# A change to a kernel

A Trainium2 kernel in raw Bass. Each change is traced through the code before it is run; then its result is given, and at the end why.

## The inputs

From the reference program:

~~~python
kernel_name = 'mk_perceiver_d1_seqx_r4_0eb1a5'
~~~

The reference program's inputs, by name, type and shape:

~~~text
x: float32 [1, 256, 256]
ctx_2048: float32 [1, 4096, 512]
mask_BxS2_if0: int32 [1, 4096]
L0_xattn_W_in: float32 [256, 256]
L0_xattn_b_in: float32 [256]
L0_xattn_g_res: float32 [256]
L0_xattn_g_init: float32 [512]
L0_attn_ln1_g: float32 [256]
L0_attn_ln1_b: float32 [256]
L0_attn_ln2_g: float32 [256]
L0_attn_ln2_b: float32 [256]
L0_attn_rms_in_w: float32 [256]
L0_attn_Wq: float32 [256, 256]
L0_attn_Wk: float32 [256, 256]
L0_attn_Wv: float32 [256, 512]
L0_attn_conv_q_w: float32 [256, 4]
L0_attn_conv_k_w: float32 [256, 4]
L0_attn_conv_v_w: float32 [512, 4]
L0_attn_Wa: float32 [256, 4]
L0_attn_dt_bias: float32 [4]
L0_attn_A_log: float32 [4]
L0_attn_Wb: float32 [256, 4]
L0_attn_Wg: float32 [256, 512]
L0_attn_o_norm_w: float32 [128]
L0_attn_Wo: float32 [512, 256]
L0_attn_W2: float32 [256, 256]
L0_attn_b2: float32 [256]
L0_ffn_Wr: float32 [256, 8]
L0_ffn_Wi: float32 [8, 256, 256]
L0_ffn_Wo: float32 [8, 256, 256]
~~~

## The kernel

This version passes the check below. Parts that the changes do not touch are left out, as marked.

~~~python
import concourse.bass as bass
from concourse import mybir
from contextlib import ExitStack
import numpy as np
T, D, P = 256, 256, 128
H, KD, VD, TAPS = 4, 64, 128, 4
E, LENS, CTXD = 8, 4096, 512
NBLK = T // P
LCOL = LENS // P
LN_EPS, RMS_EPS, QK_EPS = 1e-5, 1e-5, 1e-6
QC, KC, VC, GC, ABC, WCOLS = 0, 256, 512, 1024, 1536, 1544
LEVELS = (2, 4, 8, 16, 32)
ATANH = (1 / 15, 1 / 13, 1 / 11, 1 / 9, 1 / 7, 1 / 5, 1 / 3)
CONST = {}
_at = 0
for _name, _width in (("reset", 3 * LCOL), ("tri_lt", P), ("ident", P), ("iota16", 16), ("scol", 2),
                      ("mask_d", 16), ("mask_lt", 16), ("idxdesc", E), ("headones", 2),
                      ("decay", 3 * P), ("tri_le", P), ("tri_gt", P),
                      ("levels", 64 * (1 + len(LEVELS))), ("ident64", 64)):
    CONST[_name] = (_at, _at + _width)
    _at += _width
NFIRST = CONST["decay"][0]
NCONST = _at
G_RES, RMS_W, O_W, CONV, NCOLS = 0, 2, 4, 5, 5 + 8 * TAPS
R_GINIT, R_LN1G, R_LN1B, R_LN2G, R_LN2B, R_DTB, R_ALOG, NROWS = 0, 256, 512, 768, 1024, 1280, 1284, 1288
def shape_constants():
    c = np.zeros((P, NCONST), np.float32)
    def put(name, a):
        c[:a.shape[0], CONST[name][0]:CONST[name][1]] = a
    i = np.arange(P)
    put("ident", np.eye(P))
    put("tri_le", i[:, None] <= i[None])
    put("tri_gt", i[:, None] > i[None])
    put("tri_lt", i[:, None] < i[None])
    a, b = -np.expm1(-0.001), np.exp(-0.001)
    t = np.arange(T)
    lag = t[None, :] - t[:, None]
    L = np.where(lag >= 0, b * a ** np.maximum(lag, 0), 0.0)
    put("decay", np.concatenate([L[:P, :P], L[:P, P:], L[P:, P:]], 1))
    j = np.arange(64)
    masks = []
    for m in (1,) + LEVELS:
        up = (j[:, None] // m + 1 == j[None] // m) & (j[:, None] // m % 2 == 0)
        masks.append(np.tile(-up.astype(np.float32), (2, 1)))
    put("levels", np.concatenate(masks, 1))
    put("ident64", np.tile(np.eye(64), (2, 1)))
    put("headones", i[:, None] // KD == np.arange(2)[None])
    put("scol", i[:, None] + 1 + P * np.arange(2)[None])
    put("iota16", np.tile(np.arange(16), (P, 1)))
    put("idxdesc", np.tile(np.arange(E, 0, -1), (P, 1)))
    put("mask_d", np.eye(16))
    put("mask_lt", np.arange(16)[:, None] < np.arange(16)[None])
    put("reset", np.tile((np.arange(3 * LCOL) % LCOL != 0), (P, 1)))
    return c
def program(nc, A_x, A_ctx, A_lens, A_consts, A_cols, A_rows, A_brow, A_win, A_wcat, A_wo, A_w2, A_wr, A_wit, A_fwo, out):
    f32, bf16, i32 = mybir.dt.float32, mybir.dt.bfloat16, mybir.dt.int32
    ALU, ACT, AX = mybir.AluOpType, mybir.ActivationFunctionType, mybir.AxisListType
    ctx = ExitStack()
    with ctx:
        def sb(name, shape, dt=f32):
            return ctx.enter_context(nc.sbuf_tensor(name, shape, dt))
        def sem(name):
            return ctx.enter_context(nc.semaphore(name))
        x_in = sb("x_in", [P, NBLK, D])
        ctx_in = sb("ctx_in", [P, NBLK, CTXD])
        lens_in = sb("lens_in", [P, LCOL], i32)
        consts = sb("consts", [P, NCONST])
        cols = sb("cols", [P, NCOLS])
        rows = sb("rows", [P, NROWS])
        brow = sb("brow", [1, 2, D])
        win = sb("win", [P, 2, D])
        wcat = sb("wcat", [P, 2, WCOLS])
        wo = sb("wo", [P, H, D])
        w2 = sb("w2", [P, 2, D])
        wr = sb("wr", [P, 2, E])
        wit = sb("wit", [P, E, 2, D])
        fwo = sb("fwo", [P, E, 2, D])
        ones = sb("ones", [P, P])
        eps = sb("eps", [P, 3])
        warm = sb("warm", [P, 1])
        def C(name, parts=P):
            return consts[0:parts, CONST[name][0]:CONST[name][1]]
        ident = C("ident")
        def level_mask(i, r=slice(0, P)):
            at = CONST["levels"][0] + 64 * i
            return consts[r, at:at + 64].unsqueeze(1).broadcast_to([r.stop - r.start, H, 64])
# ... lines 87 to 91 left out
        xT = sb("xT", [P, 2, T])
# ... lines 93 to 108 left out
        lo2 = sb("lo2", [P, LCOL], i32)
        tf = sb("tf", [P, 5, LCOL])
        pos = sb("pos", [P, LCOL], i32)
        pos_hi = sb("pos_hi", [P, LCOL], i32)
        pos_lo = sb("pos_lo", [P, LCOL], i32)
        oh_hi = sb("oh_hi", [P, LCOL, 16], bf16)
        oh_lo = sb("oh_lo", [P, LCOL, 16], bf16)
        bound = sb("bound", [16, 16])
        bscan = sb("bscan", [16, 16])
        prer = sb("prer", [16, 16, 16])
        cumr = sb("cumr", [16, 16, 16])
        gT = sb("gT", [P, 2, T])
        x1 = sb("x1", [P, NBLK, D])
        st1 = sb("st1", [P, NBLK, 6])
        mv1 = sb("mv1", [P, NBLK, 2])
        sd1 = sb("sd1", [P, 2, NBLK])
        rs1 = sb("rs1", [P, 2, NBLK])
        y = sb("y", [P, NBLK, D])
        z0 = sb("z0", [P, NBLK, D])
        z = sb("z", [P, NBLK, D])
        zss = sb("zss", [P, NBLK])
        zsd = sb("zsd", [P, NBLK])
        zrs = sb("zrs", [P, NBLK])
        hh = xn
        hT = sb("hT", [P, 2, T])
# ... lines 134 to 161 left out
        X = sb("X", [P, NBLK, H, 64])
        XT = sb("XT", [P, NBLK, H, 64])
        U = sb("U", [P, NBLK, H, 64])
        U128 = sb("U128", [64, NBLK, H, 64])
        XTF = sb("XTF", [P, NBLK, H, P])
        vp = sb("vp", [P, NBLK, H, VD])
        F = sb("F", [P, NBLK, H, VD])
# ... lines 169 to 189 left out
        st3 = sb("st3", [P, NBLK, 6])
        mv3 = sb("mv3", [P, NBLK, 2])
        ve3 = sb("ve3", [P, NBLK])
        rs3 = sb("rs3", [P, NBLK])
        minus_half = sb("minus_half", [P, 1])
        x3 = xn
        x3T = hT
        lmax = sb("lmax", [P, NBLK])
        lsh = sb("lsh", [P, NBLK, E])
        pe_ = sb("pe_", [P, NBLK, E])
        psum_ = sb("psum_", [P, NBLK])
        prec = sb("prec", [P, NBLK])
        top = sb("top", [P, 2, NBLK])
        eqm = sb("eqm", [P, 2, NBLK, E])
        scr = sb("scr", [P, 2, NBLK, E])
        first = sb("first", [P, 2, NBLK])
        hot = sb("hot", [P, 2, NBLK, E])
        rest = sb("rest", [P, NBLK, E])
        both = sb("both", [P, NBLK, E])
        wgt0 = sb("wgt0", [P, NBLK, E])
        wgt = sb("wgt", [P, NBLK, E])
        acc = cs
        B = [ctx.enter_context(nc.psum_tensor(f"B{i}", [P, 512], f32)) for i in range(8)]
        names = """ld_x ld_ctx ld_lens ld_consts ld_cols ld_rows ld_brow ld_win ld_wcat ld_wo ld_w2 ld_wr st_out
            ones_set eps_set var_a xn_ready cs_ready limbs_summed onehots_ready bounds_ready onehot_t dep_ready
            x1_copied y_ready z0_ready var_1 z_ready hh_ready xT0 xT1 hT0 hT1 ctx_ss sd_ctx sd_a sd_b sd_z z_ss x_turned dep_done
            limb_offsets bound_counts cum_rows x1_done hh_turned ab_done gate_done ea_ready exp_a expA_ready
            decay_mm decay_exp masked_e ksq_ready kse_ready ksr_ready qsq_ready kk_done at_ready a_turned ats_ready
            x_base0 x_base1 xt_base0 xt_base1 u_done u_ready x_done x_ready xt_ready xt64_done xt64_ready u128_done u128_ready
            xt128_done xt128_ready xtf_diag v_turned vp_ready qk_done pt_ready qe_ready f_done r_done r_ready
            o_done osq_ready oms_ready sd_o og_ready og_turned ogt_ready enc_done base_ready var_2 sd_2 h2_ready
            h2_turned h2t0 h2t1 w2_done gelu_ready x2_ready var_3 rs_3 x3_ready x3_turned x3t0 x3t1 logits_done
            lsh_ready pe_ready moe_done moe_used wp_done wp_ready dve_step pool_step conv_pool conv_q
            f_ready0 f_ready1 g_masked0 g_masked1 g_ready gate_mm k0_done k1_done kss_done ld_first pool_set
            q0_done q1_done qss_done silu_k silu_q silu_v v01_done v23_done v_copied tap_last0 tap_last1 tap_last2
            tap_last3 conv_k""".split()
        S = {n: sem(n) for n in names}
        ld_moe = [sem(f"ld_moe{i}") for i in range(4)]
# ... lines 228 to 233 left out
        EARLY = 3
        wp_bank = (B[6], B[7], B[6], B[5], B[4], B[6], B[4], B[5])
        UB, XB = (B[1], B[6]), (B[7], B[0])
# ... lines 237 to 244 left out
        sum_bank = (B[1], B[6])
        moe_bank = (B[1], B[6], B[2], B[3])
        @block.sync
        def _(sp_):
            sp_.dma_start(x_in[:], A_x.rearrange("(b p) d -> p b d", p=P)).then_inc(S["ld_x"], 16)
            sp_.dma_start(consts[:, 0:NFIRST], A_consts[:, 0:NFIRST]).then_inc(S["ld_first"], 16)
            sp_.dma_start(ctx_in[:], A_ctx.rearrange("(b p) d -> p b d", p=P)).then_inc(S["ld_ctx"], 16)
            sp_.dma_start(win[:], A_win).then_inc(S["ld_win"], 16)
            sp_.dma_start(wit[:, 0:2], A_wit[:, 0:2]).then_inc(ld_moe[0], 16)
            sp_.dma_start(fwo[:, 0:2], A_fwo[:, 0:2]).then_inc(ld_moe[0], 16)
            sp_.dma_start(wcat[:], A_wcat).then_inc(S["ld_wcat"], 16)
            for i in range(1, 4):
                sp_.dma_start(wit[:, 2 * i:2 * i + 2], A_wit[:, 2 * i:2 * i + 2]).then_inc(ld_moe[i], 16)
                sp_.dma_start(fwo[:, 2 * i:2 * i + 2], A_fwo[:, 2 * i:2 * i + 2]).then_inc(ld_moe[i], 16)
            sp_.dma_start(wo[:], A_wo).then_inc(S["ld_wo"], 16)
            sp_.dma_start(w2[:], A_w2).then_inc(S["ld_w2"], 16)
            sp_.dma_start(wr[:], A_wr).then_inc(S["ld_wr"], 16)
            for b in range(NBLK):
                sp_.wait_ge(S["moe_used"], E * (b + 1))
                sp_.dma_start(out[b * P:(b + 1) * P, :], acc[:, b]).then_inc(S["st_out"], 16)
            sp_.wait_ge(S["st_out"], 16 * NBLK)
        @block.gpsimd
        def _(pool):
            n = [0]
            def link(ins):
                ins.then_inc(S["pool_step"], 1)
                n[0] += 1
                pool.wait_ge(S["pool_step"], n[0])
            pool.memset(eps[:, 0:1], RMS_EPS)
            pool.memset(eps[:, 1:2], LN_EPS * LN_EPS)
            pool.memset(eps[:, 2:3], QK_EPS).then_inc(S["eps_set"], 1)
            pool.memset(ones[:], 1.0).then_inc(S["ones_set"], 1)
            pool.memset(minus_half[:], -0.5)
            link(pool.memset(half[:], 0.5))
            for b in range(NBLK):
                pool.memset(XTF[64:P, b, :, 0:64], 0.0).then_inc(S["pool_set"], 1)
                pool.wait_ge(S["pool_set"], b + 1)
            for i in range(2):
                pool.wait_ge(S["silu_k"], i + 1)
                pool.tensor_tensor(ksq[:, i], sv[:, 2 + i], sv[:, 2 + i], ALU.mult).then_inc(S["ksq_ready"], 1)
            pool.wait_ge(S["ld_consts"], 16)
            pool.wait_ge(S["g_ready"], 1)
            pool.tensor_tensor(gM[:, 1], C("tri_le").unsqueeze(1).broadcast_to([P, H, P]),
                               g[:, 1].unsqueeze(2).broadcast_to([P, H, P]), ALU.mult).then_inc(S["g_masked1"], 1)
            def convolve(tile, i):
                for lag in range(TAPS):
                    c = CONV + TAPS * tile + TAPS - 1 - lag
                    o = cv[:, tile] if lag == 0 else vtap[:, lag - 1, lag:T]
                    mul = pool.tensor_scalar(o, vraw[:, i, 0:T - lag], cols[:, c:c + 1], 0.0, ALU.mult, ALU.add)
                    link(mul)
                    if lag == 0:
                        continue
                    add = pool.tensor_tensor(cv[:, tile, lag:T], cv[:, tile, lag:T], o, ALU.add)
                    if lag < TAPS - 1:
                        link(add)
                add.then_inc(S["conv_pool"], 1)
            pool.wait_ge(S["at_ready"], 4)
            for i in range(2):
                r = slice(64 * i, 64 * i + 64)
                link(pool.tensor_tensor(U[r, 0], AT1[r, :, r], level_mask(0, r), ALU.mult))
            pool.tensor_tensor(XT[:, 0], U[:, 0], C("ident64").unsqueeze(1).broadcast_to([P, H, 64]), ALU.add)\
                .then_inc(S["xt_base0"], 1)
            pool.wait_ge(S["v_copied"], 1)
            convolve(6, 0)
            pool.wait_ge(S["conv_pool"], 1)
            convolve(7, 1)
            pool.wait_ge(S["kse_ready"], 1)
            pool.tensor_tensor(ksr[:], kse[:], half[:], ALU.pow).then_inc(S["ksr_ready"], 1)
            for b in range(NBLK):
                pool.wait_ge(S["at_ready"], 4 * (b + 1))
                e = E1[:, :, 0:P] if b == 0 else E2[:]
                pool.tensor_tensor(e, e, C("tri_le").unsqueeze(1).broadcast_to([P, H, P]), ALU.mult)\
                    .then_inc(S["masked_e"], 1)
            pool.wait_ge(S["v_copied"], 2)
            pool.wait_ge(S["conv_pool"], 2)
            convolve(4, 0)
            pool.wait_ge(S["conv_pool"], 3)
            convolve(5, 1)
            for b in range(NBLK):
                pool.wait_ge(S["var_3"], b + 1)
                link(pool.tensor_tensor(ve3[:, b:b + 1], mv3[:, b, 1:2], eps[:, 0:1], ALU.add))
                pool.tensor_tensor(rs3[:, b:b + 1], ve3[:, b:b + 1], minus_half[:], ALU.pow).then_inc(S["rs_3"], 1)
        @block.scalar
        def _(act):
            act.dma_start(lens_in[:], A_lens.rearrange("(p c) -> p c", p=P)).then_inc(S["ld_lens"], 16)
            act.dma_start(cols[:], A_cols).then_inc(S["ld_cols"], 16)
            act.dma_start(brow[:], A_brow).then_inc(S["ld_brow"], 16)
            act.dma_start(consts[:, NFIRST:], A_consts[:, NFIRST:]).then_inc(S["ld_consts"], 16)
            act.dma_start(rows[:], A_rows.partition_broadcast(P)).then_inc(S["ld_rows"], 16)
            def evac_wp(e):
                act.wait_ge(S["wp_done"], e + 1)
                act.activation(wp[:, :, e], wp_bank[e][:].rearrange("p (m d) -> p m d", m=2), ACT.Copy)\
                    .then_inc(S["wp_ready"], 1)
            act.wait_ge(S["eps_set"], 1)
            act.activation(warm[:], eps[:, 0:1], ACT.Sqrt)
            act.wait_ge(S["var_a"], 1)
            act.activation(sd[:], mv[:, :, 1], ACT.Sqrt, scale=1.0 + RMS_EPS, bias=eps[:, 1:2]).then_inc(S["sd_a"], 1)
            act.wait_ge(S["ld_ctx"], 16)
            act.activation(sqj[:], ctx_in[:, 0], ACT.Square, accum_out=css[:, 0:1]).then_inc(S["ctx_ss"], 1)
            act.activation(sqj2[:], ctx_in[:, 1], ACT.Square, accum_out=css[:, 1:2]).then_inc(S["ctx_ss"], 1)
            act.wait_ge(S["ctx_ss"], 2)
            act.activation(csd[:], css[:], ACT.Sqrt, scale=1.0 / CTXD, bias=eps[:, 0:1]).then_inc(S["sd_ctx"], 1)
            act.wait_ge(S["x_turned"], 2)
            act.wait_ge(S["ld_cols"], 16)
            act.activation(xT[:, 1], B[1][:, 0:T], ACT.Copy, scale=cols[:, G_RES + 1:G_RES + 2]).then_inc(S["xT1"], 1)
            act.wait_ge(S["var_1"], 1)
            act.activation(sd1[:, 0], mv1[:, :, 1], ACT.Sqrt, bias=eps[:, 0:1]).then_inc(S["sd_b"], 1)
            act.activation(sd1[:, 1], mv1[:, :, 1], ACT.Sqrt, scale=1.0 + LN_EPS, bias=eps[:, 1:2]).then_inc(S["sd_b"], 1)
            evac_wp(0)
            for b in range(NBLK):
                act.wait_ge(S["z_ready"], b + 1)
                act.activation((sqj if b == 0 else sqj2)[:, 0:D], z[:, b], ACT.Square, accum_out=zss[:, b:b + 1])\
                    .then_inc(S["z_ss"], 1)
            act.wait_ge(S["z_ss"], 2)
            act.activation(zsd[:], zss[:], ACT.Sqrt, scale=1.0 / D, bias=eps[:, 2:3]).then_inc(S["sd_z"], 1)
            for b in range(NBLK):
                act.wait_ge(S["z0_ready"], b + 1)
                act.activation(x1[:, b], B[3 + b][:, 0:D], ACT.Copy).then_inc(S["x1_copied"], 1)
            act.wait_ge(S["hh_turned"], 2)
            act.activation(hT[:, 1], B[1][:, 0:T], ACT.Copy, scale=cols[:, RMS_W + 1:RMS_W + 2]).then_inc(S["hT1"], 1)
            evac_wp(1)
            evac_wp(2)
            act.wait_ge(S["ld_rows"], 16)
            act.activation(expA[:], rows[:, R_ALOG:R_ALOG + H], ACT.Exp).then_inc(S["expA_ready"], 1)
            def last_tap(tile, done):
                act.wait_ge(S[done], 1)
                at = tile_at.get(tile, 0)
                act.activation(cv[:, tile], tile_bank[tile][:, at:at + T], ACT.Copy,
                               scale=cols[:, CONV + TAPS * tile + 3:CONV + TAPS * tile + 4]).then_inc(S[f"tap_last{tile}"], 1)
            def silu(tile, conv, done):
                act.wait_ge(S[conv[0]], conv[1])
                act.activation(sv[:, tile], cv[:, tile], ACT.Silu).then_inc(S[done], 1)
            act.wait_ge(S["ea_ready"], 1)
            act.activation(ex[:], ea[:], ACT.Exp).then_inc(S["exp_a"], 1)
            last_tap(2, "k0_done")
            last_tap(3, "k1_done")
            def silu_gate(b):
                act.wait_ge(S["gate_mm"], b + 1)
                act.activation(sg[:, b].rearrange("p h v -> p (h v)"), gate_bank[b][:], ACT.Silu)\
                    .then_inc(S["gate_done"], 1)
            def copy_v(i, done):
                act.wait_ge(S[done], 1)
                if i == 1:
                    act.wait_ge(S["conv_pool"], 2)
                act.activation(vraw[:].rearrange("p i t -> p (i t)"), B[4][:], ACT.Copy)\
                    .then_inc(S["v_copied"], 1)
# ... lines 391 to 394 left out
            def decay(i, o):
                act.wait_ge(S["decay_mm"], i + 1)
                act.activation(o, decay_bank[i][:].rearrange("p (h t) -> p h t", h=H), ACT.Exp)\
                    .then_inc(S["decay_exp"], 1)
# ... lines 399 to 436 left out
            def square_o(b):
                for p_ in range(2):
                    act.wait_ge(S["o_done"], 2 * b + p_ + 1)
                    act.activation(osq[:, b, 2 * p_:2 * p_ + 2].rearrange("p h v -> p (h v)"),
                                   o_bank[b][p_][:, 0:256], ACT.Square).then_inc(S["osq_ready"], 1)
# ... lines 442 to 464 left out
            for b in range(NBLK):
                act.wait_ge(S["w2_done"], b + 1)
                act.activation(ge[:, b], sum_bank[b][:, 0:D], ACT.Gelu).then_inc(S["gelu_ready"], 1)
            act.activation(warm[:], eps[:, 0:1], ACT.Exp)
            evac_wp(6)
# ... lines 470 to 472 left out
            act.wait_ge(S["lsh_ready"], 1)
            act.activation(pe_[:], lsh[:], ACT.Exp).then_inc(S["pe_ready"], 1)
        @block.tensor
        def _(pe):
            mm = pe.matmul
            def turn(src, banks, ready, done):
                for k in range(2):
                    for b in range(NBLK):
                        if k == 0:
                            pe.wait_ge(S[ready], b + 1)
                        ins = pe.transpose(banks[k][:, b * P:(b + 1) * P], src[:, b, k * P:(k + 1) * P], ident)
                    ins.then_inc(S[done], 1)
            def moe_product(e, halves=(0, 1)):
                pe.wait_ge(ld_moe[e // 2], 32)
                if e == 2:
                    pe.wait_ge(S["wp_ready"], 1)
                for m in halves:
                    for k in range(2):
                        ins = mm(wp_bank[e][:, m * D:(m + 1) * D], wit[:, e, k, m * P:(m + 1) * P], fwo[:, e, k],
                                 start=(k == 0), stop=(k == 1))
                if m == 1:
                    ins.then_inc(S["wp_done"], 1)
            pe.wait_ge(S["ld_first"], 16)
            pe.wait_ge(S["limbs_summed"], 1)
            mm(small[:, 0:3], C("tri_lt"), lscan[:, :, LCOL - 1], start=True, stop=True).then_inc(S["limb_offsets"], 1)
            pe.wait_ge(S["ones_set"], 1)
            pe.wait_ge(S["ld_brow"], 16)
            pe.wait_ge(S["ld_x"], 16)
            for b in range(NBLK):
                mm(B[3 + b][:, 0:D], ones[0:1, :], brow[0:1, 0], start=True, stop=False)
                mm(B[3 + b][:, 0:D], ident, x_in[:, b], start=False, stop=False)
            turn(xn, (B[0], B[1]), "xn_ready", "x_turned")
            pe.wait_ge(S["xT0"], 1)
            pe.wait_ge(S["xT1"], 1)
            pe.wait_ge(S["ld_win"], 16)
            for b in range(NBLK):
                for k in range(2):
                    mm(B[3 + b][:, 0:D], xT[:, k, b * P:(b + 1) * P], win[:, k], start=False, stop=False)
            pe.wait_ge(S["onehots_ready"], 2)
            for i in range(LCOL):
                ins = mm(small[0:16, 0:16], oh_hi[:, i], oh_lo[:, i], start=(i == 0), stop=(i == LCOL - 1))
            ins.then_inc(S["bound_counts"], 1)
            pe.wait_ge(S["ld_consts"], 16)
            pe.wait_ge(S["cs_ready"], 2)
            mm(B[2][:, 0:D], C("decay")[:, 0:P], cs[:, 0], start=True, stop=True)
            mm(B[2][:, D:2 * D], C("decay")[:, P:2 * P], cs[:, 0], start=True, stop=False)
            mm(B[2][:, D:2 * D], C("decay")[:, 2 * P:3 * P], cs[:, 1], start=False, stop=True).then_inc(S["dep_done"], 1)
            pe.wait_ge(S["bounds_ready"], 1)
            mm(small[:, 0:T], ones[0:16, :], cumr[:].rearrange("p a b -> p (a b)"), start=True, stop=True)\
                .then_inc(S["cum_rows"], 1)
            pe.wait_ge(S["onehot_t"], 2)
            pe.wait_ge(S["dep_ready"], 1)
            for b in range(NBLK):
                for k in range(2):
                    ins = mm(B[3 + b][:, 0:D], gT[:, k, b * P:(b + 1) * P], dep[:, k], start=False, stop=(k == 1))
                ins.then_inc(S["x1_done"], 1)
            moe_product(0)
            moe_product(1)
            moe_product(2, (0,))
            turn(hh, (B[0], B[1]), "hh_ready", "hh_turned")
            moe_product(2, (1,))
            pe.wait_ge(S["hT0"], 1)
            pe.wait_ge(S["hT1"], 1)
            pe.wait_ge(S["ld_wcat"], 16)
            for b in range(NBLK):
                for k in range(2):
                    ins = mm(small[:, 8 * b:8 * b + 8], hT[:, k, b * P:(b + 1) * P], wcat[:, k, ABC:ABC + 8],
                             start=(k == 0), stop=(k == 1))
            ins.then_inc(S["ab_done"], 1)
            def project(tile):
                at, c = tile_at.get(tile, 0), tile_col[tile]
                for k in range(2):
                    ins = mm(tile_bank[tile][:, at:at + T], wcat[:, k, c:c + P], hT[:, k], start=(k == 0), stop=(k == 1))
                return ins
            project(2).then_inc(S["k0_done"], 1)
            pe.wait_ge(S["y_ready"], 2)
            project(3).then_inc(S["k1_done"], 1)
            for b in range(NBLK):
# ... lines 551 to 556 left out
            def squares(sq, col, done):
                for b in range(NBLK):
                    for i in range(2):
                        at = col + H * b + 2 * i
                        ins = mm(small[:, at:at + 2], sq[:, i, b * P:(b + 1) * P], C("headones"), start=True, stop=True)
                ins.then_inc(S[done], 1)
            def gram(a0, done, parities=(0, 1)):
                for odd in parities:
                    r = slice(64 * odd, 64 * odd + 64)
                    for blk in range(NBLK):
                        for i in range(2):
                            at, t = (2 * blk + i) * P, slice(blk * P, (blk + 1) * P)
                            ins = mm(gram_bank[odd][:, at:at + P], sv[r, 2 + i, t], sv[r, a0 + i, t],
                                     start=True, stop=True)
                    ins.then_inc(S[done], 1)
            def cross_gram(a0, done):
                for odd in range(2):
                    r = slice(64 * odd, 64 * odd + 64)
                    for i in range(2):
                        ins = mm(cross_bank[odd][:, i * P:(i + 1) * P], sv[r, 2 + i, 0:P], sv[r, a0 + i, P:T],
                                 start=True, stop=True)
                    ins.then_inc(S[done], 1)
# ... lines 579 to 591 left out
            def turn_a(b):
                pe.wait_ge(S["at_ready"], 4 * (b + 1))
                if b == 0:
                    pe.wait_ge(S["gate_done"], 2)
                for h in range(H):
                    src = AT1[:, h, 0:P] if b == 0 else AT2[:, h]
                    ins = pe.transpose(XB[b][:, h * P:(h + 1) * P], src, ident)
                ins.then_inc(S["a_turned"], 1)
# ... lines 600 to 608 left out
            def tiles64(b, fn):
                for h in range(H):
                    for i in range(2):
                        ins = fn(h, slice(64 * i, 64 * i + 64))
                return ins
            def double_u(level, b):
                if level == 0:
                    pe.wait_ge(S["ats_ready"], b + 1)
                    pe.wait_ge(S[f"xt_base{b}"], 1)
                else:
                    pe.wait_ge(S["xt_ready"], 2 * (level - 1) + b + 1)
                tiles64(b, lambda h, r: mm(UB[b][r, 64 * h:64 * h + 64], Ats[r, b, h, r], XT[r, b, h],
                                           start=True, stop=True)).then_inc(S["u_done"], 1)
            def double_x(level, b):
                pe.wait_ge(S["u_ready"], 2 * level + b + 1)
                tiles64(b, lambda h, r: mm(XB[b][r, 64 * h:64 * h + 64], U[r, b, h], X[r, b, h],
                                           start=False, stop=True, skip_group_check=True))\
                    .then_inc(S["x_done"], 1)
            def turn_v(b):
                pe.wait_ge(S["wp_ready"], 5)
                pe.wait_ge(S["silu_v"], 4)
                if b == 1:
                    pe.wait_ge(S["qe_ready"], 1)
                for h in range(H):
                    ins = pe.transpose(v_bank[b][:, h * P:(h + 1) * P], sv[:, 4 + h, b * P:(b + 1) * P], ident)
                ins.then_inc(S["v_turned"], 1)
            for level in range(len(LEVELS)):
# ... lines 636 to 653 left out
                for b in range(NBLK):
                    double_x(level, b)
                    if level == len(LEVELS) - 1:
                        tiles64(b, lambda h, r: mm(UB[b][r, 256 + 64 * h:256 + 64 * h + 64], X[r, b, h], U[r, b, h],
                                                   start=True, stop=True)).then_inc(S["xt64_done"], 1)
                if level == 0:
                    project(1).then_inc(S["q1_done"], 1)
# ... lines 661 to 680 left out
            for b in range(NBLK):
# ... lines 682 to 686 left out
                ins.then_inc(S["xt128_done"], 1)
            def heads(banks, p_, lhs, rhs, start=True, stop=True):
                for i in range(2):
                    h = 2 * p_ + i
                    ins = mm(banks[p_][:, i * VD:(i + 1) * VD], lhs(h), rhs[:, h], start=start, stop=stop,
                             skip_group_check=True)
                return ins
# ... lines 694 to 726 left out
                mm(sum_bank[b][:, 0:D], ident, y[:, b], start=True, stop=False)
            for b in range(NBLK):
                pe.wait_ge(S["og_ready"], 4 * (b + 1))
                for h in range(H):
                    ins = pe.transpose(turn_bank[b][:, h * P:(h + 1) * P], og[:, b, h], ident)
                ins.then_inc(S["og_turned"], 1)
            pe.wait_ge(S["ld_wo"], 16)
            for b in range(NBLK):
                pe.wait_ge(S["ogt_ready"], b + 1)
                for h in range(H):
                    ins = mm(sum_bank[b][:, 0:D], ogT[:, b, h], wo[:, h], start=False, stop=(h == H - 1))
                ins.then_inc(S["enc_done"], 1)
                if b == 0:
                    moe_product(6, (0,))
            for b in range(NBLK):
                pe.wait_ge(S["base_ready"], b + 1)
                mm(sum_bank[b][:, 0:D], ones[0:1, :], brow[0:1, 1], start=True, stop=False)
            turn(h2, turn_bank, "h2_ready", "h2_turned")
            moe_product(6, (1,))
            pe.wait_ge(S["ld_w2"], 16)
            pe.wait_ge(S["h2t0"], 1)
            pe.wait_ge(S["h2t1"], 1)
            for b in range(NBLK):
                for k in range(2):
                    ins = mm(sum_bank[b][:, 0:D], h2T[:, k, b * P:(b + 1) * P], w2[:, k], start=False, stop=(k == 1))
                ins.then_inc(S["w2_done"], 1)
            moe_product(7)
            turn(x3, turn_bank, "x3_ready", "x3_turned")
            pe.wait_ge(S["ld_wr"], 16)
            pe.wait_ge(S["wp_ready"], 8)
            pe.wait_ge(S["x3t0"], 1)
# ... lines 758 to 776 left out
        def _(dve):
            n = [0]
            def mark(ins):
                ins.then_inc(S["dve_step"], 1)
                n[0] += 1
                return n[0]
            def need(k):
                dve.wait_ge(S["dve_step"], k)
            def link(ins):
                need(mark(ins))
            ts, tt, stt = dve.tensor_scalar, dve.tensor_tensor, dve.scalar_tensor_tensor
            dve.wait_ge(S["ld_x"], 16)
            for b in range(NBLK):
                k = mark(dve.bn_stats(st[:, b], x_in[:, b]))
            dve.wait_ge(S["ld_lens"], 16)
            ts(limb[:, 0], lens_in[:], 2047, None, ALU.bitwise_and)
            need(k)
# ... lines 794 to 799 left out
            dve.tensor_tensor_scan(lscan[:].rearrange("p l c -> p (l c)"), C("reset"),
                                   limb[:].rearrange("p l c -> p (l c)"), 0.0, ALU.mult, ALU.add)\
                .then_inc(S["limbs_summed"], 1)
            dve.wait_ge(S["sd_a"], 1)
            link(dve.reciprocal(rstd[:], sd[:]))
            dve.wait_ge(S["var_a"], 1)
            ts(xn[:, 0], x_in[:, 0], mv[:, 0, 0:1], rstd[:, 0:1], ALU.subtract, ALU.mult).then_inc(S["xn_ready"], 1)
            dve.wait_ge(S["limb_offsets"], 1)
            dve.wait_ge(S["limbs_summed"], 1)
            k = mark(tt(csum[:], lscan[:], small[:, 0:3].unsqueeze(2).broadcast_to([P, 3, LCOL]), ALU.add))
            ts(xn[:, 1], x_in[:, 1], mv[:, 1, 0:1], rstd[:, 1:2], ALU.subtract, ALU.mult).then_inc(S["xn_ready"], 1)
            need(k)
            k = mark(ts(ca0[:], csum[:, 0], 11, None, ALU.logical_shift_right))
# ... lines 813 to 819 left out
            k = mark(tt(s2_[:], csum[:, 2], ca1[:], ALU.add))
            dve.wait_ge(S["x_turned"], 1)
            dve.wait_ge(S["ld_cols"], 16)
            ts(xT[:, 0], B[0][:, 0:T], cols[:, G_RES:G_RES + 1], None, ALU.mult).then_inc(S["xT0"], 1)
            need(k)
            link(ts(lo2[:], s2_[:], 1023, None, ALU.bitwise_and))
# ... lines 826 to 834 left out
            for oh, p_ in ((oh_hi, pos_hi), (oh_lo, pos_lo)):
                tt(oh[:], p_[:].unsqueeze(2).broadcast_to([P, LCOL, 16]),
                   C("iota16").unsqueeze(1).broadcast_to([P, LCOL, 16]), ALU.is_equal).then_inc(S["onehots_ready"], 1)
            dve.wait_ge(S["sd_ctx"], 1)
            link(dve.reciprocal(crs[:], csd[:]))
            for b in range(NBLK):
                ts(cs[:, b], ctx_in[:, b, 0:D], crs[:, b:b + 1], None, ALU.mult).then_inc(S["cs_ready"], 1)
            dve.wait_ge(S["bound_counts"], 1)
            link(ts(bound[:], small[0:16, 0:16], 1.0, None, ALU.min))
            dve.wait_ge(S["ones_set"], 1)
            link(dve.tensor_tensor_scan(bscan[:], ones[0:16, 0:16], bound[:], 0.0, ALU.mult, ALU.add))
            link(tt(prer[:], bscan[:].unsqueeze(1).broadcast_to([16, 16, 16]),
                    C("mask_d", 16).unsqueeze(2).broadcast_to([16, 16, 16]), ALU.mult))
            stt(cumr[:], C("mask_lt", 16).unsqueeze(2).broadcast_to([16, 16, 16]), bscan[:, 15:16], prer[:],
                ALU.mult, ALU.add).then_inc(S["bounds_ready"], 1)
            dve.wait_ge(S["dep_done"], 1)
            dve.wait_ge(S["ld_rows"], 16)
            tt(dep[:], B[2][:].rearrange("p (b d) -> p b d", b=2),
               rows[:, R_GINIT:R_GINIT + D].unsqueeze(1).broadcast_to([P, 2, D]), ALU.mult).then_inc(S["dep_ready"], 1)
            dve.wait_ge(S["cum_rows"], 1)
            for k in range(2):
# ... lines 856 to 861 left out
            dve.bn_aggr(mv1[:, 0], st1[:, 0])
            dve.bn_aggr(mv1[:, 1], st1[:, 1]).then_inc(S["var_1"], 1)
            dve.wait_ge(S["var_1"], 1)
            for b in range(NBLK):
# ... lines 866 to 892 left out
            def tap(tile, lag, done=None):
                if lag == 1:
                    dve.wait_ge(S[f"tap_last{tile}"], 1)
                else:
                    need(tap_at[tile])
                c, at = CONV + TAPS * tile + TAPS - 1 - lag, tile_at.get(tile, 0)
                ins = stt(cv[:, tile, lag:T], tile_bank[tile][:, at:at + T - lag], cols[:, c:c + 1], cv[:, tile, lag:T],
                          ALU.mult, ALU.add)
                if lag < TAPS - 1:
                    tap_at[tile] = mark(ins)
                else:
                    ins.then_inc(S[done], 1)
# ... lines 905 to 942 left out
            def scale_gram(blk, done, o, ready):
                if blk == 0:
                    dve.wait_ge(S[done], 2)
                for h in range(H):
                    at = (2 * blk + h // 2) * P
                    stt(o[:, h, 0:P], gram_bank[h % 2][:, at:at + P], cfac[:, blk, h:h + 1],
                        (E1, E2)[blk][:, h, 0:P], ALU.mult, ALU.mult).then_inc(S[ready], 1)
            def scale_cross(done, o, ready):
                dve.wait_ge(S[done], 4)
                for h in range(H):
                    at = h // 2 * P
                    stt(o[:, h, P:T], cross_bank[h % 2][:, at:at + P], cfac[:, 0, h:h + 1],
                        E1[:, h, P:T], ALU.mult, ALU.mult).then_inc(S[ready], 1)
# ... lines 956 to 969 left out
            def turned_v(b):
                dve.wait_ge(S["v_turned"], b + 1)
                tt(vp[:, b], v_bank[b][:].rearrange("p (h v) -> p h v", h=H),
                   ksr[:, b].unsqueeze(2).broadcast_to([P, H, VD]), ALU.mult).then_inc(S["vp_ready"], 1)
            for level in range(len(LEVELS)):
                last = level == len(LEVELS) - 1
# ... lines 976 to 993 left out
                if level == 3:
                    for i in range(2):
                        dve.wait_ge(S["silu_q"], i + 1)
                        tt(qsq[:, i], sv[:, i], sv[:, i], ALU.mult).then_inc(S["qsq_ready"], 1)
                if last:
                    dve.wait_ge(S["ksr_ready"], 1)
# ... lines 1000 to 1024 left out
            def copy_f(b):
                dve.wait_ge(S["f_done"], 2 * b + 2)
                dve.tensor_copy(F[:, b, 2:4].rearrange("p h v -> p (h v)"), f_bank[b][1][:, 0:256])\
                    .then_inc(S["f_ready1"], 1)
# ... lines 1029 to 1041 left out
            for b in range(NBLK):
                dve.wait_ge(S["osq_ready"], 2 * (b + 1))
                link(dve.tensor_reduce(oms[:, b], osq[:, b], AX.X, ALU.add))
                stt(omv[:, b], oms[:, b], 1.0 / VD, qe[:, b], ALU.mult, ALU.add).then_inc(S["oms_ready"], 1)
                dve.wait_ge(S["sd_o"], b + 1)
                link(dve.reciprocal(ors[:, b], osd[:, b]))
# ... lines 1048 to 1050 left out
            for b in range(NBLK):
# ... lines 1052 to 1059 left out
                stt(h2[:, b], h0[:, b], rs2[:, b:b + 1], rows[:, R_LN2B:R_LN2B + D], ALU.mult, ALU.add)\
                    .then_inc(S["h2_ready"], 1)
                tt(base[:, b], w, x1[:, b], ALU.add).then_inc(S["base_ready"], 1)
            dve.wait_ge(S["h2_turned"], 1)
            dve.tensor_copy(h2T[:, 0], turn_bank[0][:, 0:T]).then_inc(S["h2t0"], 1)
            dve.wait_ge(S["base_ready"], 2)
            for b in range(NBLK):
                dve.wait_ge(S["gelu_ready"], b + 1)
                tt(x2[:, b], ge[:, b], base[:, b], ALU.add).then_inc(S["x2_ready"], 1)
                dve.wait_ge(S["x2_ready"], b + 1)
                link(dve.bn_stats(st3[:, b], x2[:, b]))
# ... lines 1071 to 1073 left out
                dve.wait_ge(S["rs_3"], b + 1)
                ts(x3[:, b], x2[:, b], mv3[:, b, 0:1], rs3[:, b:b + 1], ALU.subtract, ALU.mult)\
                    .then_inc(S["x3_ready"], 1)
            dve.wait_ge(S["x3_turned"], 1)
            dve.tensor_copy(x3T[:, 0], turn_bank[0][:, 0:T]).then_inc(S["x3t0"], 1)
            def over(a):
                return a.unsqueeze(2).broadcast_to([P, NBLK, E])
            dve.wait_ge(S["logits_done"], 1)
            lg = small[:, 0:16].rearrange("p (b e) -> p b e", b=NBLK)
            link(dve.tensor_reduce(lmax[:], lg, AX.X, ALU.max))
            tt(lsh[:], lg, over(lmax[:]), ALU.subtract).then_inc(S["lsh_ready"], 1)
            dve.wait_ge(S["pe_ready"], 1)
            k = mark(dve.tensor_reduce(psum_[:], pe_[:], AX.X, ALU.add))
            src = pe_
            for i in range(2):
                link(dve.tensor_reduce(top[:, i], src[:], AX.X, ALU.max))
                link(tt(eqm[:, i], src[:], over(top[:, i]), ALU.is_equal))
                link(tt(scr[:, i], eqm[:, i], C("idxdesc").unsqueeze(1).broadcast_to([P, NBLK, E]), ALU.mult))
                link(dve.tensor_reduce(first[:, i], scr[:, i], AX.X, ALU.max))
                link(tt(hot[:, i], scr[:, i], over(first[:, i]), ALU.is_equal))
                if i == 0:
                    link(stt(rest[:], hot[:, 0], -2.0, pe_[:], ALU.mult, ALU.add))
                    src = rest
            link(dve.reciprocal(prec[:], psum_[:]))
            link(tt(both[:], hot[:, 0], hot[:, 1], ALU.add))
            link(tt(wgt0[:], both[:], pe_[:], ALU.mult))
            link(tt(wgt[:], wgt0[:], over(prec[:]), ALU.mult))
            m = 0
            for b in range(NBLK):
                for pair in range(E // 2):
                    bank = moe_bank[m % 4]
                    dve.wait_ge(S["moe_done"], m + 1)
                    for i in range(2):
                        e = 2 * pair + i
                        if e > 0:
                            dve.wait_ge(S["moe_used"], E * b + e)
                        ins = stt(acc[:, b], bank[:, i * D:(i + 1) * D], wgt[:, b, e:e + 1],
                                  x2[:, b] if e == 0 else acc[:, b], ALU.mult, ALU.add)
                        ins.then_inc(S["moe_used"], 1)
                    m += 1
def kernel(**inputs):
# ... lines 1115 to 1119 left out
    def tiles(m, n):
        return _np.ascontiguousarray(m.reshape(n, P, -1).transpose(1, 0, 2))
    def columns(v, n):
        return v.reshape(n, P).T
    def taps(m, n):
        return m.reshape(n, P, TAPS).transpose(1, 0, 2).reshape(P, n * TAPS)
    arrays = {
        "x": a["x"].reshape(T, D),
        "ctx": _np.ascontiguousarray(a["ctx_2048"].reshape(-1, CTXD)[:T]),
        "lens": a["mask_BxS2_if0"].reshape(LENS),
        "consts": shape_constants(),
        "cols": _np.ascontiguousarray(_np.concatenate([
            columns(a["L0_xattn_g_res"], 2), columns(a["L0_attn_rms_in_w"], 2), columns(a["L0_attn_o_norm_w"], 1),
            taps(a["L0_attn_conv_q_w"], 2), taps(a["L0_attn_conv_k_w"], 2), taps(a["L0_attn_conv_v_w"], 4)], 1)),
        "rows": _np.concatenate([a["L0_xattn_g_init"][:D], a["L0_attn_ln1_g"], a["L0_attn_ln1_b"],
                                 a["L0_attn_ln2_g"], a["L0_attn_ln2_b"], a["L0_attn_dt_bias"], a["L0_attn_A_log"]]),
        "brow": _np.stack([a["L0_xattn_b_in"], a["L0_attn_b2"]])[None],
        "win": tiles(a["L0_xattn_W_in"].T, 2),
        "wcat": tiles(_np.concatenate([a["L0_attn_Wq"], a["L0_attn_Wk"], a["L0_attn_Wv"], a["L0_attn_Wg"],
                                       a["L0_attn_Wa"], a["L0_attn_Wb"]], 1), 2),
        "wo": tiles(a["L0_attn_Wo"], H),
        "w2": tiles(a["L0_attn_W2"], 2),
        "wr": tiles(a["L0_ffn_Wr"], 2),
        "wit": _np.ascontiguousarray(a["L0_ffn_Wi"].reshape(E, D, 2, P).transpose(3, 0, 2, 1)),
        "fwo": _np.ascontiguousarray(a["L0_ffn_Wo"].reshape(E, 2, P, D).transpose(2, 0, 1, 3)),
    }
    nc = _bacc.Bacc("TRN2", target_bir_lowering=False, num_devices=1)
    args = [nc.dram_tensor(f"in_{k}", v.shape, _mybir.dt.from_np(v.dtype), kind="ExternalInput").ap()
            for k, v in arrays.items()]
    args.append(nc.dram_tensor("out_0", (T, D), _mybir.dt.float32, kind="ExternalOutput").ap())
# ... lines 1150 to 1153 left out
~~~

## The check

Each version is built for the chip and then run in the instruction-level simulator with its race detector on. The run must end, and the outputs must be finite and agree with the reference within bounds. A version can fail by a data race, a semaphore race, a deadlock, NaN or inf, wrong values, a read of memory that it has not written, or a refusal by the build. The simulator fills memory that was never written with NaN and refuses most reads of bytes that still belong to an earlier tile.

## Change 1, to the kernel above

~~~diff
--- before.py
+++ after.py
@@ -14,7 +14,7 @@
 CONST = {}
 _at = 0
 for _name, _width in (("reset", 3 * LCOL), ("tri_lt", P), ("ident", P), ("iota16", 16), ("scol", 2),
-                      ("mask_d", 16), ("mask_lt", 16), ("idxdesc", E), ("headones", 2),
+                      ("mask_d", 16), ("mask_lt", 16), ("earlier", E * E), ("headones", 2),
                       ("decay", 3 * P), ("tri_le", P), ("tri_gt", P),
                       ("levels", 64 * (1 + len(LEVELS))), ("ident64", 64)):
     CONST[_name] = (_at, _at + _width)
@@ -22,7 +22,7 @@
 NFIRST = CONST["decay"][0]
 NCONST = _at
 G_RES, RMS_W, O_W, CONV, NCOLS = 0, 2, 4, 5, 5 + 8 * TAPS
-R_GINIT, R_LN1G, R_LN1B, R_LN2G, R_LN2B, R_DTB, R_ALOG, NROWS = 0, 256, 512, 768, 1024, 1280, 1284, 1288
+R_GINIT, R_BIN, R_LN1G, R_LN1B, R_LN2G, R_LN2B, R_DTB, R_ALOG, NROWS = 0, 256, 512, 768, 1024, 1280, 1536, 1540, 1544
 def shape_constants():
     c = np.zeros((P, NCONST), np.float32)
     def put(name, a):
@@ -47,12 +47,12 @@
     put("headones", i[:, None] // KD == np.arange(2)[None])
     put("scol", i[:, None] + 1 + P * np.arange(2)[None])
     put("iota16", np.tile(np.arange(16), (P, 1)))
-    put("idxdesc", np.tile(np.arange(E, 0, -1), (P, 1)))
+    put("earlier", np.tile((np.arange(E)[None] < np.arange(E)[:, None]).reshape(-1), (P, 1)))
     put("mask_d", np.eye(16))
     put("mask_lt", np.arange(16)[:, None] < np.arange(16)[None])
     put("reset", np.tile((np.arange(3 * LCOL) % LCOL != 0), (P, 1)))
     return c
-def program(nc, A_x, A_ctx, A_lens, A_consts, A_cols, A_rows, A_brow, A_win, A_wcat, A_wo, A_w2, A_wr, A_wit, A_fwo, out):
+def program(nc, A_x, A_ctx, A_lens, A_consts, A_cols, A_rows, A_b2, A_win, A_wcat, A_wo, A_w2, A_wr, A_wit, A_fwo, out):
     f32, bf16, i32 = mybir.dt.float32, mybir.dt.bfloat16, mybir.dt.int32
     ALU, ACT, AX = mybir.AluOpType, mybir.ActivationFunctionType, mybir.AxisListType
     ctx = ExitStack()
@@ -67,7 +67,7 @@
         consts = sb("consts", [P, NCONST])
         cols = sb("cols", [P, NCOLS])
         rows = sb("rows", [P, NROWS])
-        brow = sb("brow", [1, 2, D])
+        b2row = sb("b2row", [1, D])
         win = sb("win", [P, 2, D])
         wcat = sb("wcat", [P, 2, WCOLS])
         wo = sb("wo", [P, H, D])
@@ -118,6 +118,7 @@
         prer = sb("prer", [16, 16, 16])
         cumr = sb("cumr", [16, 16, 16])
         gT = sb("gT", [P, 2, T])
+        xb = sb("xb", [P, NBLK, D])
         x1 = sb("x1", [P, NBLK, D])
         st1 = sb("st1", [P, NBLK, 6])
         mv1 = sb("mv1", [P, NBLK, 2])
@@ -199,20 +200,18 @@
         pe_ = sb("pe_", [P, NBLK, E])
         psum_ = sb("psum_", [P, NBLK])
         prec = sb("prec", [P, NBLK])
-        top = sb("top", [P, 2, NBLK])
-        eqm = sb("eqm", [P, 2, NBLK, E])
-        scr = sb("scr", [P, 2, NBLK, E])
-        first = sb("first", [P, 2, NBLK])
-        hot = sb("hot", [P, 2, NBLK, E])
-        rest = sb("rest", [P, NBLK, E])
-        both = sb("both", [P, NBLK, E])
+        equal = sb("equal", [P, NBLK, E, E])
+        larger = sb("larger", [P, NBLK, E, E])
+        tied = sb("tied", [P, NBLK, E, E])
+        before = sb("before", [P, NBLK, E, E])
+        rank = sb("rank", [P, NBLK, E])
         wgt0 = sb("wgt0", [P, NBLK, E])
         wgt = sb("wgt", [P, NBLK, E])
         acc = cs
         B = [ctx.enter_context(nc.psum_tensor(f"B{i}", [P, 512], f32)) for i in range(8)]
-        names = """ld_x ld_ctx ld_lens ld_consts ld_cols ld_rows ld_brow ld_win ld_wcat ld_wo ld_w2 ld_wr st_out
+        names = """ld_x ld_ctx ld_lens ld_consts ld_cols ld_rows ld_b2 ld_win ld_wcat ld_wo ld_w2 ld_wr st_out
             ones_set eps_set var_a xn_ready cs_ready limbs_summed onehots_ready bounds_ready onehot_t dep_ready
-            x1_copied y_ready z0_ready var_1 z_ready hh_ready xT0 xT1 hT0 hT1 ctx_ss sd_ctx sd_a sd_b sd_z z_ss x_turned dep_done
+            xb_ready x1_copied y_ready z0_ready var_1 z_ready hh_ready xT0 xT1 hT0 hT1 ctx_ss sd_ctx sd_a sd_b sd_z z_ss x_turned dep_done
             limb_offsets bound_counts cum_rows x1_done hh_turned ab_done gate_done ea_ready exp_a expA_ready
             decay_mm decay_exp masked_e ksq_ready kse_ready ksr_ready qsq_ready kk_done at_ready a_turned ats_ready
             x_base0 x_base1 xt_base0 xt_base1 u_done u_ready x_done x_ready xt_ready xt64_done xt64_ready u128_done u128_ready
@@ -279,6 +278,10 @@
             for b in range(NBLK):
                 pool.memset(XTF[64:P, b, :, 0:64], 0.0).then_inc(S["pool_set"], 1)
                 pool.wait_ge(S["pool_set"], b + 1)
+            pool.wait_ge(S["ld_x"], 16)
+            pool.wait_ge(S["ld_rows"], 16)
+            for b in range(NBLK):
+                pool.tensor_tensor(xb[:, b], x_in[:, b], rows[:, R_BIN:R_BIN + D], ALU.add).then_inc(S["xb_ready"], 1)
             for i in range(2):
                 pool.wait_ge(S["silu_k"], i + 1)
                 pool.tensor_tensor(ksq[:, i], sv[:, 2 + i], sv[:, 2 + i], ALU.mult).then_inc(S["ksq_ready"], 1)
@@ -328,7 +331,7 @@
         def _(act):
             act.dma_start(lens_in[:], A_lens.rearrange("(p c) -> p c", p=P)).then_inc(S["ld_lens"], 16)
             act.dma_start(cols[:], A_cols).then_inc(S["ld_cols"], 16)
-            act.dma_start(brow[:], A_brow).then_inc(S["ld_brow"], 16)
+            act.dma_start(b2row[:], A_b2).then_inc(S["ld_b2"], 16)
             act.dma_start(consts[:, NFIRST:], A_consts[:, NFIRST:]).then_inc(S["ld_consts"], 16)
             act.dma_start(rows[:], A_rows.partition_broadcast(P)).then_inc(S["ld_rows"], 16)
             def evac_wp(e):
@@ -495,19 +498,13 @@
             pe.wait_ge(S["ld_first"], 16)
             pe.wait_ge(S["limbs_summed"], 1)
             mm(small[:, 0:3], C("tri_lt"), lscan[:, :, LCOL - 1], start=True, stop=True).then_inc(S["limb_offsets"], 1)
-            pe.wait_ge(S["ones_set"], 1)
-            pe.wait_ge(S["ld_brow"], 16)
-            pe.wait_ge(S["ld_x"], 16)
-            for b in range(NBLK):
-                mm(B[3 + b][:, 0:D], ones[0:1, :], brow[0:1, 0], start=True, stop=False)
-                mm(B[3 + b][:, 0:D], ident, x_in[:, b], start=False, stop=False)
             turn(xn, (B[0], B[1]), "xn_ready", "x_turned")
             pe.wait_ge(S["xT0"], 1)
             pe.wait_ge(S["xT1"], 1)
             pe.wait_ge(S["ld_win"], 16)
             for b in range(NBLK):
                 for k in range(2):
-                    mm(B[3 + b][:, 0:D], xT[:, k, b * P:(b + 1) * P], win[:, k], start=False, stop=False)
+                    mm(B[3 + b][:, 0:D], xT[:, k, b * P:(b + 1) * P], win[:, k], start=(k == 0), stop=False)
             pe.wait_ge(S["onehots_ready"], 2)
             for i in range(LCOL):
                 ins = mm(small[0:16, 0:16], oh_hi[:, i], oh_lo[:, i], start=(i == 0), stop=(i == LCOL - 1))
@@ -517,6 +514,9 @@
             mm(B[2][:, 0:D], C("decay")[:, 0:P], cs[:, 0], start=True, stop=True)
             mm(B[2][:, D:2 * D], C("decay")[:, P:2 * P], cs[:, 0], start=True, stop=False)
             mm(B[2][:, D:2 * D], C("decay")[:, 2 * P:3 * P], cs[:, 1], start=False, stop=True).then_inc(S["dep_done"], 1)
+            for b in range(NBLK):
+                pe.wait_ge(S["xb_ready"], b + 1)
+                mm(B[3 + b][:, 0:D], ident, xb[:, b], start=False, stop=False)
             pe.wait_ge(S["bounds_ready"], 1)
             mm(small[:, 0:T], ones[0:16, :], cumr[:].rearrange("p a b -> p (a b)"), start=True, stop=True)\
                 .then_inc(S["cum_rows"], 1)
@@ -736,13 +736,15 @@
                 for h in range(H):
                     ins = mm(sum_bank[b][:, 0:D], ogT[:, b, h], wo[:, h], start=False, stop=(h == H - 1))
                 ins.then_inc(S["enc_done"], 1)
-                if b == 0:
-                    moe_product(6, (0,))
-            for b in range(NBLK):
+            moe_product(6)
+            def add_b2(b):
                 pe.wait_ge(S["base_ready"], b + 1)
-                mm(sum_bank[b][:, 0:D], ones[0:1, :], brow[0:1, 1], start=True, stop=False)
+                mm(sum_bank[b][:, 0:D], ones[0:1, :], b2row[:], start=True, stop=False)
+            pe.wait_ge(S["ones_set"], 1)
+            pe.wait_ge(S["ld_b2"], 16)
+            add_b2(0)
             turn(h2, turn_bank, "h2_ready", "h2_turned")
-            moe_product(6, (1,))
+            add_b2(1)
             pe.wait_ge(S["ld_w2"], 16)
             pe.wait_ge(S["h2t0"], 1)
             pe.wait_ge(S["h2t1"], 1)
@@ -1083,20 +1085,19 @@
             link(dve.tensor_reduce(lmax[:], lg, AX.X, ALU.max))
             tt(lsh[:], lg, over(lmax[:]), ALU.subtract).then_inc(S["lsh_ready"], 1)
             dve.wait_ge(S["pe_ready"], 1)
-            k = mark(dve.tensor_reduce(psum_[:], pe_[:], AX.X, ALU.add))
-            src = pe_
-            for i in range(2):
-                link(dve.tensor_reduce(top[:, i], src[:], AX.X, ALU.max))
-                link(tt(eqm[:, i], src[:], over(top[:, i]), ALU.is_equal))
-                link(tt(scr[:, i], eqm[:, i], C("idxdesc").unsqueeze(1).broadcast_to([P, NBLK, E]), ALU.mult))
-                link(dve.tensor_reduce(first[:, i], scr[:, i], AX.X, ALU.max))
-                link(tt(hot[:, i], scr[:, i], over(first[:, i]), ALU.is_equal))
-                if i == 0:
-                    link(stt(rest[:], hot[:, 0], -2.0, pe_[:], ALU.mult, ALU.add))
-                    src = rest
-            link(dve.reciprocal(prec[:], psum_[:]))
-            link(tt(both[:], hot[:, 0], hot[:, 1], ALU.add))
-            link(tt(wgt0[:], both[:], pe_[:], ALU.mult))
+            other = pe_[:].unsqueeze(2).broadcast_to([P, NBLK, E, E])
+            own = pe_[:].unsqueeze(3).broadcast_to([P, NBLK, E, E])
+            dve.tensor_reduce(psum_[:], pe_[:], AX.X, ALU.add)
+            k = mark(tt(equal[:], other, own, ALU.is_equal))
+            tt(larger[:], other, own, ALU.is_gt)
+            need(k)
+            k = mark(tt(tied[:], equal[:], C("earlier").rearrange("p (e j) -> p e j", e=E).unsqueeze(1)
+                        .broadcast_to([P, NBLK, E, E]), ALU.mult))
+            dve.reciprocal(prec[:], psum_[:])
+            need(k)
+            link(tt(before[:], larger[:], tied[:], ALU.add))
+            link(dve.tensor_reduce(rank[:], before[:], AX.X, ALU.add))
+            link(stt(wgt0[:], rank[:], 2.0, pe_[:], ALU.is_lt, ALU.mult))
             link(tt(wgt[:], wgt0[:], over(prec[:]), ALU.mult))
             m = 0
             for b in range(NBLK):
@@ -1131,9 +1132,9 @@
         "cols": _np.ascontiguousarray(_np.concatenate([
             columns(a["L0_xattn_g_res"], 2), columns(a["L0_attn_rms_in_w"], 2), columns(a["L0_attn_o_norm_w"], 1),
             taps(a["L0_attn_conv_q_w"], 2), taps(a["L0_attn_conv_k_w"], 2), taps(a["L0_attn_conv_v_w"], 4)], 1)),
-        "rows": _np.concatenate([a["L0_xattn_g_init"][:D], a["L0_attn_ln1_g"], a["L0_attn_ln1_b"],
+        "rows": _np.concatenate([a["L0_xattn_g_init"][:D], a["L0_xattn_b_in"], a["L0_attn_ln1_g"], a["L0_attn_ln1_b"],
                                  a["L0_attn_ln2_g"], a["L0_attn_ln2_b"], a["L0_attn_dt_bias"], a["L0_attn_A_log"]]),
-        "brow": _np.stack([a["L0_xattn_b_in"], a["L0_attn_b2"]])[None],
+        "b2": a["L0_attn_b2"][None],
         "win": tiles(a["L0_xattn_W_in"].T, 2),
         "wcat": tiles(_np.concatenate([a["L0_attn_Wq"], a["L0_attn_Wk"], a["L0_attn_Wv"], a["L0_attn_Wg"],
                                        a["L0_attn_Wa"], a["L0_attn_Wb"]], 1), 2),
~~~

### Trace

1. The diff, in order:
   - `CONST` swaps `idxdesc` (8 columns) for `earlier` (64).
   - The row offsets gain `R_BIN`, and `NROWS` becomes 1544.
   - `put("earlier", ...)` fills the new table.
   - `A_brow`/`brow` become `A_b2`/`b2row`.
   - `xb` is new.
   - The top-2 buffers are replaced by `equal`, `larger`, `tied`, `before` and `rank`.
   - Semaphore `ld_brow` becomes `ld_b2`, and `xb_ready` is new.
   - Pool gains two adds into `xb`.
   - ACT loads `b2row`.
   - PE drops three waits and four early matmuls on B[3], B[4]; the `win` matmuls now open the groups, and an `ident` by `xb` matmul follows `dep_done`.
   - Near the tail, `moe_product(6)` is whole and the b2 adds straddle `turn(h2)`.
   - DVE computes the top-2 by rank.
   - The host arrays `rows` and `b2` follow.

2. Constants. `earlier` sits before `decay`, so it lies in the part below `NFIRST`, which goes from 412 to 468 columns, and `ld_first` carries it. DVE's first wait on `ld_first` is not printed. DVE reads `C("reset")` from the same DMA early on, and `idxdesc` lived there too, so the same ordering covers it. All `C` slices are computed from the table, so they shift together.

3. Rows. There are nine names and nine values: 0, 256, 512, 768, 1024, 1280, 1536, 1540, 1544. The concatenation is g_init 256, b_in 256, four LN vectors of 256 (to 1536), dt_bias 4, A_log 4, giving 1544. `R_ALOG:R_ALOG + H` is 1540:1544, within `NROWS`. `b2` is (1, 256) into `b2row` [1, 256]. The `arrays` order keeps `b2` where `brow` was, matching `A_b2`.

4. Space. Added bytes per partition: 224 consts, 1024 rows, 2048 `xb`, four tables of 512 and 64 for `rank`. Removed: 1024 from `brow` and about 550 of top-2 scratch. Net growth is under 4 KiB; the total cannot be formed with declarations left out. One more semaphore joins the list.

5. Who writes `xb` before PE reads it? Pool waits `ld_x` 16 and `ld_rows` 16, each fed by a single DMA, then does two adds, each incrementing `xb_ready`. PE waits 1 before `xb[:, 0]` and 2 before `xb[:, 1]`. All operands are SBUF, which Pool may use. Could Pool's new wait form a cycle? `rows` is loaded from ACT's queue before any ACT wait, and `x_in` from SP's first line. Neither depends on Pool, so no cycle forms.

6. Groups in B[3] and B[4]. Previously `ones` by `brow` had start=True. Now for b=0: k=0 starts in B[3], k=1 accumulates; b=1 does the same in B[4]. The start clears bits in that bank only. Between there and the `xb` matmul PE writes `small` and B[2]. Does `small` share B[3] or B[4]? Its binding is left out, but the earlier code held open sums in both banks across the same `small` matmuls, with start=True on them, so sharing would already have destroyed sums. Then `xb` accumulates with start=False and `gT` by `dep` with stop on k=1. The sum is xW + x + b_in + gated term, equal to before apart from rounding order.

7. Waits removed from PE: `ones_set`, `ld_brow`, `ld_x`. The next printed read of `ones` on PE is the `cumr` broadcast. It follows `bounds_ready`, which DVE raises after its own `dve.wait_ge(S["ones_set"], 1)`. So Pool's memset precedes DVE's wait, which precedes PE: ordered transitively. `x_in` is no longer read by PE. `ident` is covered by `ld_first`. `b2row` is read after `pe.wait_ge(S["ld_b2"], 16)`.

8. `moe_product(6)` writes B[4] in both halves. Half 0 now comes later than before, half 1 earlier, ahead of `turn(h2)`. Could half 1 overwrite something live in columns 256:512? The bank's earlier users must already have finished for half 0 to be placed after enc b=0. Their readers' lines are partly left out, so only that bank-level argument is available. Is B[4] in `turn_bank` (left out)? Half 0 of expert 6 used to survive `turn(h2, turn_bank)`, which writes columns 0:256 of both banks; that excludes it. `wp_done` still takes its seventh increment here, before expert 7, and `evac_wp(6)` wants 7.

9. `add_b2(0)` waits `base_ready` 1; `turn(h2)` waits `h2_ready` 1 and 2; `add_b2(1)` waits `base_ready` 2. DVE issues h2 0, base 0, h2 1, base 1, with no printed wait on `h2_turned` until after the loop. No deadlock appears. Formerly the turn followed `base_ready` 2. Now it may run while DVE computes `base[:, 1]`. The turn writes `turn_bank`, whose previous contents were consumed by `ogt_ready` 2, which PE waited for. `w` comes from unprinted lines; if it is the encoder sum it is in B[1] or B[6], which cannot be `turn_bank`, because the og transposes ran while those sums were open. An `h2T` alias to `x1` or `w` is not shown.

10. Sums on B[1]: start by `add_b2(0)`, transposes elsewhere, then `w2` matmuls with start=False. B[6]: the same with `add_b2(1)`. `w2_done` follows both. Values hold.

11. DVE rank shapes. `other[b,e,j] = pe[b,j]`, `own[b,e,j] = pe[b,e]`. Each has three free dims with zero steps; the Trainium skill's VectorE operand page gives the tensor-tensor layout three 3-D patterns, and partitions are encoded separately, so this fits. `earlier[e,j]` is 1 for j < e. For e=0 it is all zero, for e=3 j=0..2, for e=7 j=0..6. Rank counts larger plus earlier equals. Rank 0 and 1 are kept: `(rank < 2.0) * pe`. With a tie at the top the first two indices win, exactly as the old first-index scheme did. Then `prec` divides by the full sum, as before.

12. DVE ordering. Suspicion: `psum_` and `larger` carry no increment. `psum_` is issued before `equal`; `need(k)` waits for `equal`, and the PSUM page of the Trainium skill calls VectorE's queue strict FIFO. The existing pair of `bn_aggr` relies on the second's `var_1` increment in the same way. So `reciprocal` reads a finished `psum_`. `larger` precedes `tied`, and the second `need(k)` waits for `tied` before `before` reads both. `prec` is issued after `tied` and before `before`; the latter's `link`, then the links on `rank` and `wgt0`, precede the read in `wgt`. `tied` reads `equal` after its wait. The final link guards `wgt` for the expert loop. `dve_step` is raised only by DVE in order, with no skipped count.

13. Weighing. Nothing printed yields a fault. The riskiest new access is the read of `prec` in `wgt`, closed by `link(tt(before[:], ...))` issued after the reciprocal. Next comes PE's read of `ones` without its own wait, closed by `bounds_ready`. What remains is an unprinted alias around `h2T` or a late reader of B[4]. The forecast is that the version passes.

Verdict before the run: it passes the check (chance of passing: 88 in 100).

### Result

The version passed the check.

## Why change 1 passed

A near version failed with a data race:

~~~text
RaceCondition: Single-core race (core 0)
READ(psum_) without proper synchronization with prior op WRITE(psum_) which is DVE instruction #197, but this READ is only synchronized with DVE instructions through #196.
Prior Instruction I-1277 : DVE TensorReduce out=[dt.float32@psum__set:[[2, 128], [1, 2]]] in=[dt.float32@pe__set:[[16, 128], [8, 2], [1, 8]]] op=AluOpType.add axis=AxisListType.X 
Current Instruction I-1280 : DVE Reciprocal out=[dt.float32@prec_set:[[2, 128], [1, 2]]] in=[dt.float32@psum__set:[[2, 128], [1, 2]]] 
~~~

From that version to this one:

~~~diff
--- before.py
+++ after.py
@@ -1088,4 +1088,5 @@
             other = pe_[:].unsqueeze(2).broadcast_to([P, NBLK, E, E])
             own = pe_[:].unsqueeze(3).broadcast_to([P, NBLK, E, E])
+            dve.tensor_reduce(psum_[:], pe_[:], AX.X, ALU.add)
             k = mark(tt(equal[:], other, own, ALU.is_equal))
             tt(larger[:], other, own, ALU.is_gt)
@@ -1093,9 +1094,7 @@
             k = mark(tt(tied[:], equal[:], C("earlier").rearrange("p (e j) -> p e j", e=E).unsqueeze(1)
                         .broadcast_to([P, NBLK, E, E]), ALU.mult))
-            dve.tensor_reduce(psum_[:], pe_[:], AX.X, ALU.add)
-            need(k)
-            k = mark(tt(before[:], larger[:], tied[:], ALU.add))
             dve.reciprocal(prec[:], psum_[:])
             need(k)
+            link(tt(before[:], larger[:], tied[:], ALU.add))
             link(dve.tensor_reduce(rank[:], before[:], AX.X, ALU.add))
             link(stt(wgt0[:], rank[:], 2.0, pe_[:], ALU.is_lt, ALU.mult))
~~~

The new top-2 code leaves three DVE instructions without an increment of their own: the `psum_` reduction, the `larger` comparison and the reciprocal into `prec`. With no explicit drain between write and read, each result must be covered by a later marked instruction whose wait comes before the read.

In this version `dve.tensor_reduce(psum_[:], ...)` stands ahead of `k = mark(tt(equal[:], ...))`. The first `need(k)` waits on `equal`, issued after the reduction, so `dve.reciprocal(prec[:], psum_[:])` is covered. The second `need(k)` waits on `tied`, issued after `larger`, and so covers the read by `before`. `link(tt(before[:], ...))`, issued after the reciprocal, covers `prec` for `wgt`.

The near version issued the reduction after `tied` was marked. Its `need(k)` therefore reached only `tied`, and `before` was marked but not waited for ahead of the reciprocal. The message says this: the write of `psum_` is DVE instruction #197, the read is synchronized only through #196, and the pair is I-1277 and I-1280.

The message shows the checker's rule: a wait covers DVE instructions through the one whose increment it awaits, and issue order alone is not enough. The Trainium skill's VectorE page also says the DRAIN does not make a same-engine read-after-write safe. The passing version on a chip: not run.

The trace in hindsight. The forecast was right. Step 12 decided it: it asked about the missing increments on `psum_` and `larger`, and closed them with `need(k)` on `equal` and then on `tied`. The near version's message confirms how such a wait counts. Recounted: `NFIRST` 412 to 468, `NROWS` 1544, and SBUF growth 5408 - 1568 = 3840 bytes per partition.

Steps 2, 6, 8 and 9 leaned on left-out lines: the first wait on `ld_first`, the bank of `small`, earlier users of B[4], and `w`, `turn_bank` and `h2T`. The pass leaves no fault the check detects there on the simulated run. Step 13 named the read of `prec` in `wgt` as the riskiest, while the near version broke at the read of `psum_` by the reciprocal that writes `prec`; step 12 had covered that too.

To carry over. When DVE instructions are reordered and some carry no increment, check for each unmarked write that the wait before its reader is on an instruction issued after that write, not before it.
